# A change to a kernel

A Trainium2 kernel in Tile. Each change is traced through the code before it is run; then its result is given, and at the end why.

## The inputs

From the reference program:

~~~python
kernel_name = 'mk_seq_preln_d1_jaxref_r4_3aadac'
_drawn_inputs = setup_inputs
def setup_inputs(seed: int=0):
    np.random.seed(seed)
    _w = jnp.asarray
    def _L0_attn_setup():
        import jax, jax.numpy as jnp
        import numpy as np
        B, S, D = (4, 256, 512)
        H, G = (16, 2)
        HD = D // H
        def rotate_half(x):
            x1, x2 = (x[..., :x.shape[-1] // 2], x[..., x.shape[-1] // 2:])
            return jnp.concatenate([-x2, x1], axis=-1)
        key = jax.random.key(seed)
        ks = jax.random.split(key, 9)
        scale = 0.02
        return {'x': jax.random.normal(ks[0], (B, S, D), jnp.float32), 'wq': jax.random.normal(ks[1], (D, D), jnp.float32) * scale, 'bq': jnp.zeros((D,), jnp.float32), 'wk': jax.random.normal(ks[2], (D, G * HD), jnp.float32) * scale, 'bk': jnp.zeros((G * HD,), jnp.float32), 'wv': jax.random.normal(ks[3], (D, G * HD), jnp.float32) * scale, 'bv': jnp.zeros((G * HD,), jnp.float32), 'wo': jax.random.normal(ks[4], (D, D), jnp.float32) * scale, 'bo': jnp.zeros((D,), jnp.float32)}
    _L0_attn_in = _L0_attn_setup()
    def _L0_ffn_setup():
        import jax, jax.numpy as jnp
        import numpy as np
        E4M3_MAX = 448.0
        def _quant_e4m3(t):
            amax = jnp.max(jnp.abs(t)).astype(jnp.float32)
            scale = jnp.maximum(amax / E4M3_MAX, 1e-12)
            fp8 = (t.astype(jnp.float32) / scale).astype(jnp.float8_e4m3fn)
            return (fp8, scale)
        def _scaled_mm(a_fp8, b_fp8, sa, sb):
            acc = jnp.matmul(a_fp8.astype(jnp.float32), b_fp8.astype(jnp.float32))
            return (acc * (sa * sb)).astype(jnp.bfloat16)
        key = jax.random.key(seed)
        k1, k2 = jax.random.split(key)
        x = jax.random.normal(k1, (4, 512, 512), dtype=jnp.bfloat16)
        weight = (jax.random.normal(k2, (512, 512), dtype=jnp.bfloat16) * 0.02).astype(jnp.bfloat16)
        return {'x': x, 'weight': weight}
    _L0_ffn_in = _L0_ffn_setup()
    _d = {'L0_attn_x': _L0_attn_in['x'], 'L0_attn_wq': _L0_attn_in['wq'], 'L0_attn_bq': _L0_attn_in['bq'], 'L0_attn_wk': _L0_attn_in['wk'], 'L0_attn_bk': _L0_attn_in['bk'], 'L0_attn_wv': _L0_attn_in['wv'], 'L0_attn_bv': _L0_attn_in['bv'], 'L0_attn_wo': _L0_attn_in['wo'], 'L0_attn_bo': _L0_attn_in['bo'], 'L0_ffn_weight': _L0_ffn_in['weight']}
    _x0 = _d['L0_attn_x']
    _d['L0_attn_x'] = jax.random.normal(jax.random.fold_in(jax.random.key(seed), 1), (2, 2048, 512), dtype=_x0.dtype)
    del _x0
    return _d
def setup_inputs(seed=0):
    import zlib
    import numpy as np
    out = dict(_drawn_inputs(seed))
    spreads = {'L0_attn_bq': (0.0, 0.8),
     'L0_attn_bk': (0.0, 0.8),
     'L0_attn_bv': (0.0, 0.1),
     'L0_attn_bo': (0.0, 0.1)}
    factors = {'L0_attn_wq': 8.0, 'L0_attn_wk': 8.0, 'L0_attn_wv': 8.0}
    for name, (base, spread) in spreads.items():
        noise = np.random.default_rng([zlib.crc32(name.encode()), seed]).standard_normal(out[name].shape)
        drawn = base * np.exp(spread * noise) if base else spread * noise
        out[name] = jnp.asarray(drawn.astype(out[name].dtype))
    for name, factor in factors.items():
        out[name] = (out[name] * factor).astype(out[name].dtype)
    return out
~~~

## The kernel

This version passes the check below. Lines that stand in the diff are not repeated here, as marked.

~~~python
from contextlib import ExitStack
import concourse.bass as bass
import concourse.tile as tile
from concourse import bass_isa, mybir
from concourse._compat import with_exitstack
from concourse.masks import make_identity
F32 = mybir.dt.float32
F32R = mybir.dt.float32r
BF16 = mybir.dt.bfloat16
U32 = mybir.dt.uint32
AF = mybir.ActivationFunctionType
ALU = mybir.AluOpType
AX = mybir.AxisListType
P = 128
HEADS = 16
GROUPS = 2
HD = 32
TB = 512
NT = TB // P
EPS = 1e-5
E4M3_MAX = 448.0
@with_exitstack
def preln_attn_fp8_ffn_kernel(
    ctx: ExitStack,
    tc: tile.TileContext,
    x: bass.AP,
    wq: bass.AP,
    bq: bass.AP,
    wk: bass.AP,
    bk: bass.AP,
    wv: bass.AP,
    bv: bass.AP,
    wo: bass.AP,
    bo: bass.AP,
    w_ffn: bass.AP,
    cos_t: bass.AP,
    sin_t: bass.AP,
    rot_t: bass.AP,
    out: bass.AP,
):
    nc = tc.nc
    B, S, D = x.shape
    NB = S // TB
    NTS = S // P
    NKB = S // TB
    DC = D // P
    NBLK = B * NB
# ... lines 48 to 71 stand in the diff
        t = xpool.tile([P, NT, D], F32, tag="x", name=f"x_{name}_{n}")
        nc.sync.dma_start(t, x_in[n])
        return t
    x0 = load_x(0, "kv")
    wk_sb = const.tile([P, DC, KD], F32, tag="wk", name="wk_sb")
    nc.scalar.dma_start(wk_sb, wk.rearrange("(c p) n -> p c n", p=P))
    wv_sb = const.tile([P, DC, KD], F32, tag="wv", name="wv_sb")
    nc.scalar.dma_start(wv_sb, wv.rearrange("(c p) n -> p c n", p=P))
    rot_sb = const.tile([P, P], F32, tag="rot", name="rot_sb")
    nc.scalar.dma_start(rot_sb, rot_t)
    wq_sb = const.tile([P, DC, D], F32, tag="wq", name="wq_sb")
    nc.scalar.dma_start(wq_sb, wq.rearrange("(c p) n -> p c n", p=P))
    bq_sb = const.tile([P, DC], F32, tag="bq", name="bq_sb")
    bk_sb = const.tile([KD, 1], F32, tag="bk", name="bk_sb")
    with nc.allow_non_contiguous_dma(reason="biases onto partitions"):
        nc.scalar.dma_start(bq_sb, bq.rearrange("(c p) -> p c", p=P))
        nc.scalar.dma_start(bk_sb, bk.rearrange("(p o) -> p o", o=1))
    bv_sb = const.tile([P, KD], F32, tag="bv", name="bv_sb")
    nc.scalar.dma_start(bv_sb, bv.partition_broadcast(P))
    wo_sb = const.tile([P, DC, D], F32, tag="wo", name="wo_sb")
    nc.scalar.dma_start(wo_sb, wo.rearrange("(c p) n -> p c n", p=P))
    bo_sb = const.tile([P, D], F32, tag="bo", name="bo_sb")
    nc.scalar.dma_start(bo_sb, bo.partition_broadcast(P))
    ident = const.tile([P, P], F32, tag="ident", name="ident")
    make_identity(nc, ident)
    ident_bf = const.tile([P, P], BF16, tag="ident_bf", name="ident_bf")
    nc.vector.tensor_copy(ident_bf, ident)
    neg_half = const.tile([P, NT], F32, tag="neg_half", name="neg_half")
    nc.gpsimd.memset(neg_half, -0.5)
    ones = const.tile([P, HD], F32, tag="ones", name="ones")
    nc.gpsimd.memset(ones, 1.0)
    sel = const.tile([P, 4, P], F32R, tag="sel", name="sel")
# ... lines 104 to 121 stand in the diff
        nc.gpsimd.tensor_tensor(rstd, var, neg_half, ALU.pow)
    def quantized_scale(amax, scale, inv):
        whole = small.tile([P, 1], F32, tag="whole", name="whole")
        nc.gpsimd.partition_all_reduce(whole, amax, P, bass_isa.ReduceOp.max)
        nc.vector.tensor_scalar(scale, whole, 1.0 / E4M3_MAX, 1e-12, ALU.mult, ALU.max)
        nc.vector.reciprocal(inv, scale)
    def round_e4m3(dst, v, magic):
        nc.vector.tensor_scalar(
            magic.bitcast(U32), v.bitcast(U32), 0x7F800000, None, ALU.bitwise_and
        )
        nc.vector.tensor_scalar(magic, magic, 2.0**-6, 1.5 * 2.0**20, ALU.max, ALU.mult)
        nc.gpsimd.tensor_tensor(v, v, magic, ALU.add)
        nc.vector.tensor_tensor(dst, v, magic, ALU.subtract)
# ... lines 135 to 141 stand in the diff
    rstd1 = const.tile([P, NBLK, NT], F32, tag="rstd1", name="rstd1")
    def load_tables(n):
        blk = n % NB
        csb = cs.tile([P, 2, TB], F32, tag="cs", name=f"cs_{n}")
        nc.sync.dma_start(csb[:, 0, :], cos_t[:, blk * TB : (blk + 1) * TB])
# ... lines 147 to 153 stand in the diff
                xt[:, i, :],
                mean1[:, n, i : i + 1],
                rstd1[:, n, i : i + 1],
# ... lines 157 to 170 stand in the diff
        yield
        r = bank(f"r_{name}")
        nc.tensor.matmul(r[:rows], rot_sb[:rows, :rows], q[:rows], start=True, stop=True)
        u = t2(f"u_{name}")
        nc.vector.tensor_tensor(u[:rows], r[:rows], csb[:rows, 1, :], ALU.mult)
        nc.gpsimd.tensor_tensor(q[:rows], q[:rows], csb[:rows, 0, :], ALU.mult)
# ... lines 177 to 183 stand in the diff
        kS[0, g] = key_tile("kS", 0, g)
        dkS[0, g] = key_tile("dkS", 0, g)
        for b in range(1, B):
            for what, far in (("kS", kS_far), ("dkS", dkS_far)):
                far[b, g] = dram.tile(
                    [P, S], F32, tag=f"{what}_far_{b}_{g}", name=f"{what}_far_{b}_{g}"
                )
    def fetch_keys(what, b, g):
        near, far = (kS, kS_far) if what == "kS" else (dkS, dkS_far)
        near[b, g] = key_tile(what, b, g)
        nc.sync.dma_start(near[b, g].bitcast(F32), far[b, g])
    def project_kv(n, xt=None):
        b, blk = divmod(n, NB)
        if xt is None:
            xt = load_x(n, "kv")
            yield
            yield
        csb = load_tables(n)
        yield from layernorm_stats(xt, mean1[:, n, :], rstd1[:, n, :], f"1_{n}")
        yield
        xnT = wide.tile([P, DC, TB], F32, tag="xnT", name=f"xnT_kv_{n}")
        yield from normalized(n, xt, xnT, f"kv_{n}")
# ... lines 206 to 224 stand in the diff
                nc.tensor.matmul(
                    pv[:, :KD],
                    xnT[:, c, i * P : (i + 1) * P],
                    wv_sb[:, c, :],
                    start=(c == 0),
                    stop=(c == DC - 1),
                )
            nc.vector.tensor_tensor(
                vX[b][:, blk * NT + i, :, :],
                pv[:, :KD].rearrange("p (g d) -> p g d", g=GROUPS),
# ... lines 235 to 249 stand in the diff
                    part = (lo if r >= 2 else hi)[g * HD : (g + 1) * HD, :].bitcast(F32)
                    rows = slice(r * HD, (r + 1) * HD)
                    if b == 0:
                        nc.sync.dma_start(near[b, g][rows, cols].bitcast(F32), part)
                    else:
# ... lines 255 to 332 stand in the diff
    amax2 = const.tile([P, NBLK * NT], F32, tag="amax2", name="amax2")
    y_far = [
        dram.tile([P, NT, D], F32, tag=f"y_far_{n}", name=f"y_far_{n}") for n in range(NBLK)
# ... lines 336 to 357 stand in the diff
        yield from layernorm_stats(xt, mean2[:, n, :], rstd2[:, n, :], f"2_{n}")
        yield
        for i in range(NT):
            t = t2(f"xn2_{n}_{i}")
            nc.vector.tensor_scalar(
                t,
                xt[:, i, :],
                mean2[:, n, i : i + 1],
                rstd2[:, n, i : i + 1],
                ALU.subtract,
                ALU.mult,
            )
            nc.vector.tensor_reduce(
                amax2[:, n * NT + i : n * NT + i + 1], t, AX.X, ALU.max, apply_absolute_value=True
            )
            yield
    w_scale = const.tile([P, 1], F32, tag="w_scale", name="w_scale")
    wT = const.tile([P, DC, D], BF16, tag="wT", name="wT")
    def prepare_weight():
        w = [w2.tile([P, D], BF16, tag="w2", name=f"w_ffn_{o}") for o in range(DC)]
        wmax = small.tile([P, DC], F32, tag="wmax", name="wmax")
        w_rows = w_ffn.rearrange("(c p) k -> c p k", p=P)
        for o in range(DC):
            nc.sync.dma_start(w[o], w_rows[o])
        yield
        yield
        for o in range(DC):
# ... lines 385 to 390 stand in the diff
        quantized_scale(wmax1, w_scale, inv)
        yield
        for o in range(DC):
            v = t2(f"w_scaled_{o}")
            nc.vector.tensor_scalar(v, w[o], inv, None, ALU.mult)
            magic = t2(f"w_magic_{o}")
# ... lines 397 to 403 stand in the diff
            yield
# ... lines 405 to 440 stand in the diff
                next(queue[0])
# ... lines 442 to 570 stand in the diff
    x_inv = small.tile([P, 1], F32, tag="x_inv", name="x_inv")
    quantized_scale(xmax, x_scale, x_inv)
    y_scale = small.tile([P, 1], F32, tag="y_scale", name="y_scale")
    nc.vector.tensor_tensor(y_scale, x_scale, w_scale, ALU.mult)
    for n in range(NBLK):
        yt = wide.tile([P, NT, D], F32, tag="attn", name=f"y_{n}", bufs=2)
        nc.sync.dma_start(yt, y_far[n])
        for half in range(NT // 2):
            v = ppool.tile([P, 2, D], F32, tag="p", name=f"v8_{n}_{half}")
            magic = ppool.tile([P, 2, D], F32, tag="p", name=f"magic_{n}_{half}")
            xq = ppool.tile([P, 2, D], BF16, tag="p", name=f"xq_{n}_{half}")
            for h in range(2):
                i = 2 * half + h
                nc.vector.tensor_scalar(
                    v[:, h, :],
                    yt[:, i, :],
                    mean2[:, n, i : i + 1],
                    rstd2[:, n, i : i + 1],
                    ALU.subtract,
                    ALU.mult,
                )
            nc.vector.tensor_scalar(v, v, x_inv, None, ALU.mult)
            round_e4m3(xq, v, magic)
            for h in range(2):
                i = 2 * half + h
                tp = ps_s.tile([P, DC, P], BF16, tag="s", name=f"xtp_{n}_{i}")
                for c in range(DC):
# ... lines 598 to 604 stand in the diff
                    )
                y = w2.tile([P, D], BF16, tag="w2", name=f"y_{n}_{i}")
                nc.scalar.activation(y, py, AF.Copy, scale=y_scale)
                nc.gpsimd.tensor_tensor(yt[:, i, :], yt[:, i, :], y, ALU.add)
        nc.sync.dma_start(y_out[n], yt)
_INS = [
    "L0_attn_x",
    "L0_attn_wq",
    "L0_attn_bq",
    "L0_attn_wk",
    "L0_attn_bk",
    "L0_attn_wv",
    "L0_attn_bv",
    "L0_attn_wo",
    "L0_attn_bo",
    "L0_ffn_weight",
]
_OUTS = [((2, 2048, 512), "float32")]
def _tables(seq):
    import numpy as np
    exponent = np.arange(0, HD, 2, dtype=np.float32) / np.float32(HD)
    inv_freq = np.float32(1.0) / np.power(np.float64(2500), exponent).astype(np.float32)
    freqs = np.outer(inv_freq, np.arange(seq, dtype=np.float32)).astype(np.float32)
    freqs = np.tile(freqs, (P // (HD // 2), 1))
    rot = np.zeros((P, P), np.float32)
    for m in range(P):
        lower = m % HD < HD // 2
        rot[m + HD // 2 if lower else m - HD // 2, m] = -1.0 if lower else 1.0
    return {"cos": np.cos(freqs), "sin": np.sin(freqs), "rot": rot}
def kernel(**inputs):
    import numpy as _np
    import concourse.bacc as _bacc
    import concourse.tile as _tile
    from concourse import mybir as _mybir
    from concourse.bass_utils import run_bass_kernel_spmd as _run
    nc = _bacc.Bacc("TRN2", target_bir_lowering=False, num_devices=1)
    arrays, args = {}, []
    given = {name: inputs[name] for name in _INS}
    given.update(_tables(inputs["L0_attn_x"].shape[1]))
    for name, a in given.items():
        a = _np.ascontiguousarray(a)
        arrays[f"in_{name}_dram"] = a
        args.append(nc.dram_tensor(f"in_{name}_dram", a.shape, _mybir.dt.from_np(a.dtype), kind="ExternalInput").ap())
    for i, (shape, dtype) in enumerate(_OUTS):
        dt = _mybir.dt.from_np(_np.dtype(dtype))
        args.append(nc.dram_tensor(f"out_{i}_dram", shape, dt, kind="ExternalOutput").ap())
    with _tile.TileContext(nc) as tc:
        preln_attn_fp8_ffn_kernel(tc, *args)
    r = _run(nc, [arrays], core_ids=[0])
    return r.results[0]["out_0_dram"]
~~~

## The check

Each version is built for the chip and then run in the instruction-level simulator with its race detector on. The run must end, and the outputs must be finite and agree with the reference within bounds. A version can fail by a data race, a semaphore race, a deadlock, NaN or inf, wrong values, a read of memory that it has not written, or a refusal by the build. The simulator fills memory that was never written with NaN and refuses most reads of bytes that still belong to an earlier tile. Tile gives a tile its slot at its first write; tiles of one tag take their slots in the order in which the code first writes them, while other ready work may be reordered; a deadlock over slots is found when the kernel is built. The race detector takes semaphore waits and drains, with what follows from them, as order. Queue order serves between TensorE's matmuls and transposes, except in the row-tile case below; on another engine it does not order a compute instruction's write after an earlier compute instruction's read, whatever the distance. It also counts as data races, when nothing orders them, two engines on one PSUM bank and 32-partition quadrant, reads included; two matmuls from different row tiles of one tiling mode into one bank and quadrant; and two Pool instructions in which different Q7 cores both read or both write the same 16 partitions, the cores being counted from each operand's start partition. A wait on an engine's compute instruction covers its earlier compute instructions. Most reads of SBUF or PSUM bytes last written under another tensor's name are refused, padding included.

## Change 1, to the kernel above

~~~diff
--- before.py
+++ after.py
@@ -48,24 +48,41 @@
     QUADS = HEADS // 4
     KD = GROUPS * HD
     SCALE = 1.0 / HD
+    HB = 256
+    HT = HB // P
+    HALVES = TB // HB
+    ROUND = 4
+    ROUNDS = NTS // ROUND
+    LEAD = 3
     const = ctx.enter_context(tc.tile_pool(name="const", bufs=1))
     xpool = ctx.enter_context(tc.tile_pool(name="x", bufs=2))
     keys = ctx.enter_context(tc.tile_pool(name="keys", bufs=1))
     wide = ctx.enter_context(tc.tile_pool(name="wide", bufs=1))
-    ppool = ctx.enter_context(tc.tile_pool(name="p", bufs=6))
-    papool = ctx.enter_context(tc.tile_pool(name="pa", bufs=2))
+    ppool = ctx.enter_context(tc.tile_pool(name="p", bufs=8))
+    papool = ctx.enter_context(tc.tile_pool(name="pa", bufs=3))
     w2 = ctx.enter_context(tc.tile_pool(name="w2", bufs=6))
     cs = ctx.enter_context(tc.tile_pool(name="cs", bufs=1))
     small = ctx.enter_context(tc.tile_pool(name="small", bufs=4))
     dram = ctx.enter_context(tc.tile_pool(name="dram", bufs=1, space=bass.MemoryType.DRAM))
+    ps_t = ctx.enter_context(tc.tile_pool(name="ps_t", bufs=1, space=bass.MemoryType.PSUM))
     ps_s = ctx.enter_context(tc.tile_pool(name="ps_s", bufs=2, space=bass.MemoryType.PSUM))
-    ps_t = ctx.enter_context(tc.tile_pool(name="ps_t", bufs=2, space=bass.MemoryType.PSUM))
     ps_av = ctx.enter_context(tc.tile_pool(name="ps_av", bufs=1, space=bass.MemoryType.PSUM))
-    ps_sum = ctx.enter_context(tc.tile_pool(name="ps_sum", bufs=1, space=bass.MemoryType.PSUM))
+    ps_work = ctx.enter_context(tc.tile_pool(name="ps_work", bufs=1, space=bass.MemoryType.PSUM))
     def t2(name, dtype=F32):
         return w2.tile([P, TB], dtype, tag="w2", name=name)
-    def bank(name):
-        return ps_s.tile([P, TB], F32, tag="s", name=name)
+    spread = [0]
+    def bank(name, dtype=F32):
+        shape = [P, TB * 4 // mybir.dt.size(dtype)] if dtype != F32 else [P, TB]
+        if attending[0]:
+            return ps_work.tile(shape, dtype, tag="work", name=name)
+        spread[0] += 1
+        kind = spread[0] % 4
+        if kind < 2:
+            return ps_t.tile([P, TB], F32, tag="EO"[kind], name=name)
+        if kind == 2:
+            return ps_work.tile([P, TB], F32, tag="work", name=name)
+        return ps_av.tile([P, TB], F32, tag="av", name=name)
+    attending = [False]
     x_in = x.rearrange("b (n t p) d -> (b n) p t d", t=NT, p=P)
     y_out = out.rearrange("b (n t p) d -> (b n) p t d", t=NT, p=P)
     def load_x(n, name):
@@ -104,18 +121,16 @@
     nc.gpsimd.memset(sel.bitcast(F32), 0.0)
     for j in range(4):
         nc.gpsimd.memset(sel[j * HD : j * HD + 2, j, :].bitcast(F32), -1.0)
-    mrows = []
-    for k in range(2):
-        t = const.tile([P, TB], F32R, tag=f"mrow{k}", name=f"mrow{k}")
-        nc.gpsimd.memset(t.bitcast(F32), 0.0)
-        mrows.append(t)
+    mrow = const.tile([P, HB], F32R, tag="mrow", name="mrow")
+    nc.gpsimd.memset(mrow.bitcast(F32), 0.0)
     def layernorm_stats(src, mean, rstd, name):
         stats = small.tile([P, NT, 6], F32, tag="stats", name=f"stats_{name}")
         mv = small.tile([P, NT, 2], F32, tag="mv", name=f"mv_{name}")
         for i in range(NT):
             nc.vector.bn_stats(stats[:, i, :], src[:, i, :])
             nc.vector.bn_aggr(mv[:, i, :], stats[:, i, :])
-            yield
+            if i % 2:
+                yield
         var = small.tile([P, NT], F32, tag="var", name=f"var_{name}")
         nc.vector.tensor_scalar(var, mv[:, :, 1], EPS, None, ALU.add)
         nc.vector.tensor_copy(mean, mv[:, :, 0])
@@ -135,7 +150,7 @@
     def halves(src, rows, name):
         hi = t2(f"hi_{name}", F32R)
         lo = t2(f"lo_{name}", F32R)
-        nc.gpsimd.tensor_copy(hi[:rows], src)
+        nc.scalar.copy(hi[:rows], src)
         nc.gpsimd.tensor_tensor(lo[:rows], src, hi[:rows].bitcast(F32), ALU.subtract)
         return hi, lo
     mean1 = const.tile([P, NBLK, NT], F32, tag="mean1", name="mean1")
@@ -147,7 +162,7 @@
         nc.sync.dma_start(csb[:, 1, :], sin_t[:, blk * TB : (blk + 1) * TB])
         return csb
     def normalized(n, xt, xnT, name):
-        for i in range(NT):
+        def normalize(i):
             xn = t2(f"xn_{name}_{i}")
             nc.vector.tensor_scalar(
                 xn,
@@ -157,14 +172,24 @@
                 ALU.subtract,
                 ALU.mult,
             )
-            yield
+            return xn
+        xn = normalize(0)
+        yield
+        for i in range(NT):
+            ahead = normalize(i + 1) if i + 1 < NT else None
             tp = bank(f"tp_{name}_{i}")
             for c in range(DC):
                 nc.tensor.transpose(tp[:, c * P : (c + 1) * P], xn[:, c * P : (c + 1) * P], ident)
             nc.scalar.copy(
                 xnT[:, :, i * P : (i + 1) * P], tp.rearrange("p (c t) -> p c t", c=DC)
             )
-        yield
+            xn = ahead
+            yield
+    def product(dst, lhs, rhs):
+        for c in range(DC):
+            nc.tensor.matmul(dst, lhs(c), rhs(c), start=(c == 0), stop=(c == DC - 1))
+            if c < DC - 1:
+                yield
     def rope(dst, src, bias, rows, csb, name):
         q = t2(f"q_{name}")
         nc.scalar.activation(q[:rows], src[:rows], AF.Identity, bias=bias)
@@ -177,7 +202,7 @@
         nc.gpsimd.tensor_tensor(dst, u[:rows], q[:rows], ALU.add)
         yield
     kS, dkS, kS_far, dkS_far, vX = {}, {}, {}, {}, {}
-    k_before = {}
+    kx = const.tile([KD, HB + TB], F32, tag="kx", name="kx")
     def key_tile(what, b, g):
         return keys.tile([P, S], F32R, tag=f"{what}{g}", name=f"{what}_{b}_{g}")
     for g in range(GROUPS):
@@ -206,19 +231,12 @@
         if b not in vX:
             vX[b] = wide.tile([P, NTS, GROUPS, HD], F32, tag="vX", name=f"vX_{b}", bufs=2)
         pk = bank(f"pk_{n}")
-        for c in range(DC):
-            nc.tensor.matmul(
-                pk[:KD], wk_sb[:, c, :], xnT[:, c, :], start=(c == 0), stop=(c == DC - 1)
-            )
-        kx = wide.tile([KD, P + TB], F32, tag="kx", name=f"kx_{n}")
+        yield from product(pk[:KD], lambda c: wk_sb[:, c, :], lambda c: xnT[:, c, :])
         if blk == 0:
-            nc.gpsimd.memset(kx[:, :P], 0.0)
+            nc.gpsimd.memset(kx[:, :HB], 0.0)
         else:
-            nc.gpsimd.tensor_copy(kx[:, :P], k_before.pop(b))
-        yield from rope(kx[:, P:], pk, bk_sb, KD, csb, f"k_{n}")
-        if blk < NB - 1:
-            k_before[b] = small.tile([KD, P], F32, tag="k_before", name=f"k_before_{n}", bufs=1)
-            nc.gpsimd.tensor_copy(k_before[b], kx[:, TB:])
+            nc.gpsimd.tensor_copy(kx[:, :HB], kx[:, TB:])
+        yield from rope(kx[:, HB:], pk, bk_sb, KD, csb, f"k_{n}")
         for i in range(NT):
             pv = bank(f"pv_{n}_{i}")
             for c in range(DC):
@@ -235,15 +253,14 @@
                 bv_sb.rearrange("p (g d) -> p g d", g=GROUPS),
                 ALU.add,
             )
-            if i % 2:
-                yield
+            yield
         cols = slice(blk * TB, (blk + 1) * TB)
         for what, near, far in (("k", kS, kS_far), ("dk", dkS, dkS_far)):
             if what == "k":
-                src = kx[:, P:]
+                src = kx[:, HB:]
             else:
                 src = t2(f"dk_{n}")[:KD]
-                nc.gpsimd.tensor_tensor(src, kx[:, P:], kx[:, :TB], ALU.subtract)
+                nc.gpsimd.tensor_tensor(src, kx[:, HB:], kx[:, :TB], ALU.subtract)
             hi, lo = halves(src, KD, f"{what}_{n}")
             for g in range(GROUPS):
                 for r in range(4):
@@ -255,78 +272,74 @@
                         nc.sync.dma_start(far[b, g][rows, cols], part)
             yield
     q_raw = {}
-    def project_q(n, xt=None):
-        if xt is None:
-            xt = load_x(n, "q")
-            csb = load_tables(n)
-            yield
-            yield
-        else:
-            csb = load_tables(n)
+    def project_q(n):
+        xt = load_x(n, "q")
+        csb = load_tables(n)
+        yield
+        yield
         xnT = wide.tile([P, DC, TB], F32, tag="xnT", name=f"xnT_q_{n}")
         yield from normalized(n, xt, xnT, f"q_{n}")
         q = wide.tile([P, QUADS, TB], F32, tag="q", name=f"q_{n}", bufs=2)
         for m in range(QUADS):
             pq = bank(f"pq_{n}_{m}")
-            for c in range(DC):
-                nc.tensor.matmul(
-                    pq,
-                    wq_sb[:, c, m * P : (m + 1) * P],
-                    xnT[:, c, :],
-                    start=(c == 0),
-                    stop=(c == DC - 1),
-                )
-                if c == 1:
-                    yield
+            yield from product(
+                pq, lambda c, m=m: wq_sb[:, c, m * P : (m + 1) * P], lambda c: xnT[:, c, :]
+            )
             yield from rope(q[:, m, :], pq, bq_sb[:, m : m + 1], P, csb, f"q_{n}_{m}")
         q_raw[n] = q
-    units = [(n, quad) for n in range(NBLK) for quad in range(QUADS)]
+    quads = [(n, quad) for n in range(NBLK) for quad in range(QUADS)]
+    units = [(k, half) for k in range(len(quads)) for half in range(HALVES)]
     qst = {}
-    def stack_queries(u):
-        n, quad = units[u]
+    def stack_queries(k):
+        n, quad = quads[k]
         hi, lo = halves(q_raw[n][:, quad, :], P, f"q_{n}_{quad}")
-        qst[u] = []
+        qst[k] = []
         for j in range(4):
-            t = wide.tile([P, TB], F32R, tag=f"qst{j}", name=f"qst_{u}_{j}", bufs=3)
+            t = wide.tile([P, TB], F32R, tag=f"qst{j}", name=f"qst_{k}_{j}", bufs=2)
             for r in range(4):
                 part = (lo if r % 2 else hi)[j * HD : (j + 1) * HD, :].bitcast(F32)
                 nc.sync.dma_start(t[r * HD : (r + 1) * HD, :].bitcast(F32), part)
-            qst[u].append(t)
-    def group(u):
-        return units[u][1] // (QUADS // GROUPS)
-    parts = {}
-    def scores_for_maxima(u, order):
-        b = units[u][0] // NB
-        part = small.tile([P, NT, 4, NKB], F32, tag="part", name=f"part_{u}", bufs=2)
-        parts[u] = part
-        for i, kb, j in order:
-            s = bank(f"s_{u}_{i}_{kb}_{j}")
-            nc.tensor.matmul(
-                s,
-                qst[u][j][:, i * P : (i + 1) * P],
-                kS[b, group(u)][:, kb * TB : (kb + 1) * TB],
-                start=True,
-                stop=True,
-            )
-            nc.vector.tensor_reduce(part[:, i, j, kb : kb + 1], s, AX.X, ALU.max)
-            yield
+            qst[k].append(t)
+    def batch(k):
+        return quads[k][0] // NB
+    def group(k):
+        return quads[k][1] // (QUADS // GROUPS)
+    def scores_for_maxima():
+        for u, (k, half) in enumerate(units):
+            part = small.tile([P, HT, 4, NKB], F32, tag="part", name=f"part_{u}", bufs=3)
+            for i in range(HT):
+                for kb in range(NKB):
+                    for j in range(4):
+                        s = ps_s.tile([P, TB], F32, tag="s", name=f"s_{u}_{i}_{kb}_{j}")
+                        at = (half * HT + i) * P
+                        nc.tensor.matmul(
+                            s,
+                            qst[k][j][:, at : at + P],
+                            kS[batch(k), group(k)][:, kb * TB : (kb + 1) * TB],
+                            start=True,
+                            stop=True,
+                        )
+                        nc.vector.tensor_reduce(part[:, i, j, kb : kb + 1], s, AX.X, ALU.max)
+                        if j == 1:
+                            yield u
+                    if (i, kb) == (HT - 1, NKB - 1):
+                        mview = mrow.rearrange("p (i j r) -> p i j r", i=HT, j=4)
+                        mx = small.tile([P, HT, 4], F32, tag="mx", name=f"mx_{u}")
+                        nc.vector.tensor_reduce(mx, part, AX.X, ALU.max)
+                        nc.vector.tensor_copy(mview[:, :, :, 0], mx)
+                        nc.vector.tensor_tensor(
+                            mview[:, :, :, 1], mx, mview[:, :, :, 0].bitcast(F32), ALU.subtract
+                        )
+                    yield u
     maxima = {}
     def gather_maxima(u):
-        mrow = mrows[u % 2]
-        mview = mrow.rearrange("p (i j r) -> p i j r", i=NT, j=4)
-        mx = small.tile([P, NT, 4], F32, tag="mx", name=f"mx_{u}")
-        nc.vector.tensor_reduce(mx, parts.pop(u), AX.X, ALU.max)
-        nc.vector.tensor_copy(mview[:, :, :, 0], mx)
-        nc.vector.tensor_tensor(
-            mview[:, :, :, 1], mx, mview[:, :, :, 0].bitcast(F32), ALU.subtract
-        )
         tp = bank(f"mtp_{u}")
-        for i in range(NT):
+        for i in range(HT):
             nc.tensor.transpose(
                 tp[:, i * P : (i + 1) * P], mrow[:, i * P : (i + 1) * P].bitcast(F32), ident
             )
-        mT = wide.tile([P, TB], F32R, tag="mT", name=f"mT_{u}")
-        nc.scalar.copy(mT, tp)
+        mT = wide.tile([P, HB], F32R, tag="mT", name=f"mT_{u}")
+        nc.scalar.copy(mT, tp[:, :HB])
         maxima[u] = mT
     mean2 = const.tile([P, NBLK, NT], F32, tag="mean2", name="mean2")
     rstd2 = const.tile([P, NBLK, NT], F32, tag="rstd2", name="rstd2")
@@ -336,22 +349,14 @@
     ]
     def finish_block(n, attn):
         xt = load_x(n, "res")
-        for _ in range(9):
+        for _ in range(2):
             yield
         for i in range(NT):
             nc.gpsimd.tensor_tensor(xt[:, i, :], xt[:, i, :], bo_sb, ALU.add)
-        for i in range(NT):
             po = bank(f"po_{n}_{i}")
-            for c in range(DC):
-                nc.tensor.matmul(
-                    po,
-                    attn[:, c, i * P : (i + 1) * P],
-                    wo_sb[:, c, :],
-                    start=(c == 0),
-                    stop=(c == DC - 1),
-                )
-                if c == 1:
-                    yield
+            yield from product(
+                po, lambda c, i=i: attn[:, c, i * P : (i + 1) * P], lambda c: wo_sb[:, c, :]
+            )
             nc.vector.tensor_tensor(xt[:, i, :], po, xt[:, i, :], ALU.add)
             yield
         nc.sync.dma_start(y_far[n], xt)
@@ -385,6 +390,7 @@
             nc.vector.tensor_reduce(
                 wmax[:, o : o + 1], w[o], AX.X, ALU.max, apply_absolute_value=True
             )
+            yield
         wmax1 = small.tile([P, 1], F32, tag="wmax1", name="wmax1")
         nc.vector.tensor_reduce(wmax1, wmax, AX.X, ALU.max)
         inv = const.tile([P, 1], F32, tag="winv", name="winv")
@@ -397,7 +403,7 @@
             round_e4m3(w[o], v, magic)
             yield
             yield
-            tp = ps_s.tile([P, DC, P], BF16, tag="s", name=f"wtp_{o}")
+            tp = ps_work.tile([P, DC, P], BF16, tag="work", name=f"wtp_{o}")
             for c in range(DC):
                 nc.tensor.transpose(tp[:, c, :], w[o][:, c * P : (c + 1) * P], ident_bf)
             nc.scalar.copy(wT[:, :, o * P : (o + 1) * P], tp)
@@ -405,36 +411,19 @@
     def run(steps):
         for _ in steps:
             pass
-    straight = [(i, kb, j) for kb in range(NKB) for i in range(NT) for j in range(4)]
-    by_rows = [(i, kb, j) for i in range(NT) for kb in range(NKB) for j in range(4)]
     run(project_kv(0, x0))
     run(project_q(0))
     stack_queries(0)
-    stack_queries(1)
-    first = scores_for_maxima(0, straight)
     for n in range(1, NB):
         run(project_kv(n))
-        for _ in range(NT * 4):
-            next(first)
-    run(first)
+    stack_queries(1)
+    scores = scores_for_maxima()
+    for _ in range(HT * NKB * 2):
+        next(scores)
     gather_maxima(0)
-    attns = {}
+    attending[0] = True
     queue = []
-    closing = []
     attn_of = {}
-    def enqueue(u):
-        n, quad = units[u]
-        blk = n % NB
-        if quad == 0 and n > 0:
-            queue.append(finish_block(n - 1, attn_of.pop(n - 1)))
-        if quad == 1 and n + 1 < NBLK:
-            queue.append(project_q(n + 1))
-        if n < NB and (u % 4 == 2 or u == 0) and u != NB * QUADS - 2:
-            later = NB + (0 if u == 0 else u // 4 + 1)
-            if later < NBLK:
-                queue.append(project_kv(later))
-        if u == NB * QUADS + 6:
-            queue.append(prepare_weight())
     def work():
         while queue:
             try:
@@ -442,129 +431,146 @@
                 return
             except StopIteration:
                 queue.pop(0)
-    def finish_heads(u, attn, av, sums):
-        n, quad = units[u]
-        nc.scalar.copy(attn[:, quad, :], av)
-        yield
-        yield
-        yield
-        inv = t2(f"inv_{u}")
-        nc.scalar.copy(inv, sums)
-        yield
-        for k in range(4):
-            piece = slice(k * P, (k + 1) * P)
-            nc.vector.reciprocal(inv[:, piece], inv[:, piece])
-            yield
-        nc.gpsimd.tensor_tensor(attn[:, quad, :], attn[:, quad, :], inv, ALU.mult)
-    behind = []
-    clock = 0
-    def values(u, kc, probs, av):
-        g = group(u)
-        b = units[u][0] // NB
-        for j in range(4):
-            nc.tensor.matmul(
-                av[j * HD : (j + 1) * HD, :],
-                vX[b][:, kc, g, :],
-                probs[j // 2][:, j % 2, :],
-                start=(kc == 0),
-                stop=(kc == NTS - 1),
-                tile_position=(0, j * HD),
-            )
-    def add_sums(kc, pair, sums):
-        for j in range(4):
-            nc.tensor.matmul(
-                sums[j * HD : (j + 1) * HD, :],
-                ones,
-                pair[j // 2][:, j % 2, :],
-                start=(kc == 1),
-                stop=(kc == NTS - 1),
-                tile_position=(0, j * HD),
-            )
+    def enqueue(u):
+        k, half = units[u]
+        n, quad = quads[k]
+        if half == 0 and quad == 0:
+            if n + 1 < NBLK:
+                queue.append(project_q(n + 1))
+            if NB + n < NBLK:
+                queue.append(project_kv(NB + n))
+            if n == NB:
+                queue.append(prepare_weight())
+        if half == 0:
+            if k + 1 < len(quads) and k + 1 not in qst:
+                while quads[k + 1][0] not in q_raw:
+                    work()
+                stack_queries(k + 1)
+            b = batch(k)
+            if b + 1 < B and n == (b + 1) * NB - 1:
+                if quad == 2:
+                    fetch_keys("kS", b + 1, 0)
+                    fetch_keys("dkS", b + 1, 0)
+            if b > 0 and n == b * NB and quad == 0:
+                fetch_keys("kS", b, 1)
+                fetch_keys("dkS", b, 1)
     finishing = []
-    for u, (n, quad) in enumerate(units):
-        b = n // NB
-        if quad == 0:
-            attn_of[n] = wide.tile([P, QUADS, TB], F32, tag="attn", name=f"attn_{n}", bufs=2)
-        enqueue(u)
-        if b + 1 < B:
-            left = (b + 1) * NB * QUADS - u
-            if left == 3:
-                fetch_keys("kS", b + 1, 0)
-            elif left == 2:
-                fetch_keys("dkS", b + 1, 0)
-            elif left == 1:
-                fetch_keys("kS", b + 1, 1)
-        if b > 0 and u == b * NB * QUADS:
-            fetch_keys("dkS", b, 1)
-        steps = scores_for_maxima(u + 1, by_rows) if u + 1 < len(units) else iter(())
-        g = group(u)
-        av = ps_av.tile([P, TB], F32, tag="av", name=f"av_{u}")
-        sums = ps_sum.tile([P, TB], F32, tag="sum", name=f"sums_{u}")
-        T = [ps_t.tile([P, 2, TB], F32, tag="t", name=f"T_{u}_{h}") for h in range(2)]
-        for j in range(4):
-            nc.tensor.matmul(
-                T[j // 2][:, j % 2, :], sel[:, j, :], maxima[u], start=True, stop=True
-            )
-        probs_before = None
-        for kc in range(NTS):
-            next(steps, None)
-            next(steps, None)
-            if kc in (0, 4, 8, 12):
-                next(steps, None)
-            probs = []
-            for h in range(2):
-                for j in range(2 * h, 2 * h + 2):
-                    nc.tensor.matmul(
-                        T[h][:, j % 2, :],
-                        dkS[b, g][:, kc * P : (kc + 1) * P],
-                        qst[u][j],
-                        start=False,
-                        stop=True,
-                        skip_group_check=True,
-                    )
-                p = ppool.tile([P, 2, TB], F32, tag="p", name=f"p_{u}_{kc}_{h}")
-                nc.scalar.activation(p, T[h], AF.Exp, scale=SCALE)
-                probs.append(p)
-            next(steps, None)
-            next(steps, None)
-            if kc == NTS - 1:
-                run(steps)
-                if u + 1 < len(units):
-                    gather_maxima(u + 1)
-            else:
-                if kc == 8 and u + 2 < len(units):
-                    while units[u + 2][0] not in q_raw:
+    def finish_heads(u, avs):
+        k, half = units[u]
+        n, quad = quads[k]
+        both = w2.tile([P, 2, HB], F32, tag="w2", name=f"both_{u}")
+        nc.scalar.copy(both, avs)
+        yield
+        for c in range(HB // P):
+            piece = both[:, 1, c * P : (c + 1) * P]
+            nc.vector.reciprocal(piece, piece)
+            yield
+        nc.gpsimd.tensor_tensor(
+            attn_of[n][:, quad, half * HB : (half + 1) * HB], both[:, 0, :], both[:, 1, :], ALU.mult
+        )
+        if quad == QUADS - 1 and half == HALVES - 1:
+            queue.append(finish_block(n, attn_of.pop(n)))
+    def step_finishing():
+        for f in list(finishing):
+            if next(f, "end") == "end":
+                finishing.remove(f)
+    def columns(u, chunks, probs, pairs, avs):
+        k, half = units[u]
+        for kc, p in zip(chunks, probs):
+            for j in range(4):
+                nc.tensor.matmul(
+                    avs[j * HD : (j + 1) * HD, 0, :],
+                    vX[batch(k)][:, kc, group(k), :],
+                    p[:, j, :],
+                    start=(kc == 0),
+                    stop=(kc == NTS - 1),
+                    tile_position=(0, j * HD),
+                    skip_group_check=True,
+                )
+        for i, pa in enumerate(pairs):
+            for j in range(4):
+                nc.tensor.matmul(
+                    avs[j * HD : (j + 1) * HD, 1, :],
+                    ones,
+                    pa[:, j, :],
+                    start=False,
+                    stop=(chunks[-1] == NTS - 1 and i == len(pairs) - 1),
+                    tile_position=(0, j * HD),
+                    skip_group_check=True,
+                )
+    def add_pair(u, kc, a, b):
+        pa = papool.tile([P, 4, HB], F32, tag="pa", name=f"pa_{u}_{kc}")
+        nc.gpsimd.tensor_tensor(pa, a, b, ALU.add)
+        return pa
+    def close_round(before):
+        u, r, chunks, probs, pairs = before
+        if r == 0:
+            avs_of[u] = ps_av.tile([P, 2, HB], F32, tag="av", name=f"avs_{u}")
+        columns(u, chunks, probs, pairs, avs_of[u])
+        if r == ROUNDS - 1:
+            f = finish_heads(u, avs_of.pop(u))
+            next(f)
+            finishing.append(f)
+    avs_of = {}
+    before = None
+    with tc.manual_schedule():
+        for _ in range(LEAD):
+            next(scores)
+        for u, (k, half) in enumerate(units):
+            n, quad = quads[k]
+            if half == 0 and quad == 0:
+                attn_of[n] = wide.tile(
+                    [P, QUADS, TB], F32, tag="attn", name=f"attn_{n}", bufs=2
+                )
+            enqueue(u)
+            banks = [
+                ps_t.tile([P, 4, HB], F32, tag="EO"[parity], name=f"T_{u}_{parity}")
+                for parity in range(2)
+            ]
+            for r in range(ROUNDS):
+                chunks = list(range(r * ROUND, (r + 1) * ROUND))
+                probs, pairs = [], []
+                for slot, kc in enumerate(chunks):
+                    T = banks[kc % 2]
+                    if kc < 2:
+                        for j in range(4):
+                            nc.tensor.matmul(
+                                T[:, j, :],
+                                sel[:, j, :],
+                                maxima[u],
+                                start=(j % 2 == 0),
+                                stop=True,
+                                skip_group_check=True,
+                            )
+                    for j in range(4):
+                        nc.tensor.matmul(
+                            T[:, j, :],
+                            dkS[batch(k), group(k)][:, kc * P : (kc + 1) * P],
+                            qst[k][j][:, half * HB : (half + 1) * HB],
+                            start=False,
+                            stop=True,
+                            skip_group_check=True,
+                        )
+                    p = ppool.tile([P, 4, HB], F32, tag="p", name=f"p_{u}_{kc}")
+                    nc.scalar.activation(p, T, AF.Exp, scale=SCALE)
+                    probs.append(p)
+                    next(scores, None)
+                    step_finishing()
+                    if slot == 1:
+                        pairs.append(add_pair(u, kc, *probs[:2]))
+                    if slot in (1, 2) or (slot == 3 and n < NB):
                         work()
-                    stack_queries(u + 2)
-                work()
-            for item in [f for f in behind if f[0] <= clock]:
-                item[1]()
-                behind.remove(item)
-            behind.append((clock + 1, lambda a=(u, kc, probs, av): values(*a)))
-            if kc % 2:
-                pair = []
-                for h in range(2):
-                    pa = papool.tile([P, 2, TB], F32, tag="pa", name=f"pa_{u}_{kc}_{h}")
-                    nc.gpsimd.tensor_tensor(pa, probs_before[h], probs[h], ALU.add)
-                    pair.append(pa)
-                behind.append((clock + 3, lambda a=(kc, pair, sums): add_sums(*a)))
-            probs_before = probs
-            for f in list(finishing):
-                if f[0] <= clock and next(f[1], "end") == "end":
-                    finishing.remove(f)
-            clock += 1
-        finishing.append((clock, finish_heads(u, attn_of[n], av, sums)))
-    while behind or finishing:
-        for item in [f for f in behind if f[0] <= clock]:
-            item[1]()
-            behind.remove(item)
-        for f in list(finishing):
-            if f[0] <= clock and next(f[1], "end") == "end":
-                finishing.remove(f)
-        clock += 1
-    while queue:
-        work()
-    run(finish_block(NBLK - 1, attn_of.pop(NBLK - 1)))
+                    if r == ROUNDS - 1 and slot == 3 and u + 1 < len(units):
+                        gather_maxima(u + 1)
+                if before is not None:
+                    close_round(before)
+                pairs.append(add_pair(u, kc, *probs[2:]))
+                before = (u, r, chunks, probs, pairs)
+        close_round(before)
+        while finishing:
+            step_finishing()
+        while queue:
+            work()
     xmax = small.tile([P, 1], F32, tag="xmax", name="xmax")
     nc.vector.tensor_reduce(xmax, amax2, AX.X, ALU.max)
     x_scale = small.tile([P, 1], F32, tag="x_scale", name="x_scale")
@@ -598,7 +604,7 @@
                     nc.tensor.transpose(tp[:, c, :], xq[:, h, c * P : (c + 1) * P], ident_bf)
                 xqT = w2.tile([P, DC, P], BF16, tag="w2", name=f"xqT_{n}_{i}")
                 nc.scalar.copy(xqT, tp)
-                py = ps_t.tile([P, D], F32, tag="t", name=f"py_{n}_{i}")
+                py = ps_t.tile([P, D], F32, tag="EO"[i % 2], name=f"py_{n}_{i}")
                 for c in range(DC):
                     nc.tensor.matmul(
                         py, xqT[:, c, :], wT[:, c, :], start=(c == 0), stop=(c == DC - 1)
~~~

### Trace

1. The diff, in order.
 - Constants and pools: `HB=256`, `ROUND=4`, `LEAD=3`. `p` goes 6→8 and `pa` 2→3. PSUM has `ps_t` tags E and O, `ps_s` 2, `ps_av` 1, `ps_work` 1. `bank()` uses "work" only, once `attending[0]` is set.
 - `mrow` is one const tile. `layernorm_stats` has fewer yields. `halves` copies on ScalarE.
 - `normalized` runs one tile ahead. `product` yields between matmuls.
 - `kx` is a const tile with a 256-column history, and `k_before` goes.
 - `project_q`, `stack_queries` (qst bufs 3→2), the scores generator, `gather_maxima`, `finish_block` and `prepare_weight` change.
 - The main loop is rewritten inside `tc.manual_schedule()`, with av and sums sharing a bank. The tail uses tags E and O.

2. PSUM space. `T` is [P,4,256] F32, 4 KiB, two banks. E and O take 4, `ps_s` 2, av 1, work 1: 8 banks of 8. It fits exactly.

3. SBUF growth. `p` +8 KiB, `pa` +4, qst −8 (four tags, one 2 KiB buffer fewer each), mrow −3, mT −1, kx +0.5, k_before −0.5. The net is about zero, and no overflow follows.

4. Are T's accumulation bits right? `start=(j % 2 == 0)`: j=0 clears the first bank and writes columns 0..255; j=1 has no start and finds clear bits, so it overwrites. j=2 and j=3 do the same in the second bank. The Trainium skill's PSUM page gives this idiom (first_mm only on the first matmul of that bank and quadrant, later groups on disjoint columns). Chunks 0 and 1 start E and O; chunk kc adds `dkS[kc]` to what kc−2 left. `dk = kx[:, HB:] - kx[:, :TB]` is a difference over 256 columns, two chunks, and the history is zeroed for blk 0. It telescopes to the key of chunk kc. For blk>0, `kx[:, TB:]` is columns 512..767, the last 256. Right.

5. The shared av bank. `columns` starts only at kc==0, each j clearing its own 32-partition quadrant, and the sums in the second half have `start=False`. At round 0 all four kc are issued before any sum, so the first sum overwrites. No row tiles differ (K=128). Closed.

6. Slots of `p`, `pa` and av in code order. A round makes 4 `p` while `before` holds 4: 8 of 8, released by `close_round`. `pa`: two of `before` and one new make 3; the fourth comes after the close. `avs_u` is first written at the end of round 1 of u, and `avs_{u-1}` is copied out at the end of round 0. These pools suit exactly the written order.

7. Maxima. Each unit has 2·4·2 = 16 yields. The prologue takes 16, and `mrow` is written before the last. With LEAD 3, unit 1 is complete after 13 more steps and 3 of unit 2 follow; `gather_maxima(1)` reads unit 1's row. Unit u+2's row is 13 steps into the next unit. `qst` for k+1 is stacked at half 0, when k−1 has no more readers. Closed.

8. Does `fetch_keys` at block 3, quad 2 come after `project_kv(7)` wrote `far`? By then 4 units × 12 `work()` calls = 48. `project_q(4)` has 2+5+4·(3+2) = 27 yields; `project_kv(7)` has 2+2+1+5+3+2+4+2 = 21. The sum is 48, and the last yield follows the last DMA. It is just in time. The earlier queue drains: at least 96 calls per block against about 73 yields.

9. The "work" tag has one slot. Who holds it across a yield? `product` yields after c=0, 1, 2 with `pq` partly accumulated, and its reader (the rope activation) comes after c=3. What else writes "work" between? `gather_maxima(u + 1)` calls `bank(f"mtp_{u}")` at `r == ROUNDS - 1 and slot == 3`, outside the queue. Where is the queue at those points?
 - `project_q(1)`: yields 1..7 hold nothing (load and normalization). m=0: 8, 9, 10 hold `pq`, and 11, 12 do not. m=1: 13..15 hold. m=2: 18..20 hold. m=3: 23, 24, 25 hold, and 26, 27 do not.
 - Unit 0 (n=0<NB) makes 3 calls × 4 rounds = 12. At `gather_maxima(1)` the position is yield 12, free.
 - Unit 1 makes 12 more: yield 24, held. `enqueue` adds no calls in units 0 and 1, since `k + 1` = 1 is already in `qst`.

10. So at the end of unit 1, `pq_1_3` has had its c=0 and c=1 matmuls, and its c=2, c=3 and the activation are written later, from unit 2's `work()`. `gather_maxima(2)` transposes into `mtp_2`, which needs the only "work" slot. The release of `pq_1_3` waits for its last accessor. On TensorE, in written order, the transposes stand before c=2. They wait for the release, the release waits for the activation, and the activation for c=3, behind the transposes. That is a cycle.

11. Could the scheduler move c=2 and c=3 ahead of the transposes? In ordinary scheduling they are ready work and could go first. The loop is under `tc.manual_schedule()`, whose name and the pools sized in step 6 point to the written order; its implementation is not printed. Block 1 meets the same position (24 calls into `project_q(2)`).

12. A second place: `w2` has six slots. `prepare_weight` holds four `w`, then takes `v` and `magic`. `finish_heads` holds `both` across several steps. Where they coincide, a seventh is wanted and the release is written later. Possible, but after step 10's point.

13. Remaining places. ScalarE reads and writes SBUF in `halves`. GpSimd takes no PSUM operand. `finish_block` writes `xt` per i after its add. `wT` and `y_far` are written before the tail. None of these fails.

14. Weighing. Arithmetic and bank bits hold. The fault is the single "work" slot, held by `pq_1_3` across `gather_maxima(2)`, a cycle on the written order that the build would find. The doubt is only whether the manual schedule keeps that order. The forecast is a deadlock over slots.

Verdict before the run: it deadlocks (chance of passing: 33 in 100).

### Result

The version deadlocked.

~~~text
DeadlockException: Deadlock detected!
Tile pa_1_15_1599 (needed by I-1600, InstTensorTensor from kernel.py::503) is waiting for a slot of tag 'pa' of pool 'pa' (bufs=3); all of that tag's slots are held by pa_1_11_1504, pa_1_13_1535, pa_1_9_1449.
Tile mtp_2_1570 (needed by I-1571, InstMatmult from kernel.py::338) is waiting for a slot of tag 'work' of pool 'ps_work' (bufs=1); all of that tag's slots are held by pq_1_3_1555.
If the tiles on a line above must be live at the same time, raise bufs= for their tag or give some of them another tag.
  line 657, in kernel: with _tile.TileContext(nc) as tc:
~~~

## Trying a fix

Steps 9 and 10: `mtp_2` (I-1571) waits on `pq_1_3`. The `pa_1_15` line follows: `close_round` stands behind those transposes. `mtp` needs a tag with a slot free at that point, as one never held across a yield has: "s". Step 12's overlap also occurs, with `both_35`, at `prepare_weight`'s o=0; here `v` is made to wait for `finishing`.

~~~diff
--- before.py
+++ after.py
@@ -334,5 +334,5 @@
     maxima = {}
     def gather_maxima(u):
-        tp = bank(f"mtp_{u}")
+        tp = ps_s.tile([P, TB], F32, tag="s", name=f"mtp_{u}")
         for i in range(HT):
             nc.tensor.transpose(
@@ -398,4 +398,6 @@
         yield
         for o in range(DC):
+            while finishing:
+                yield
             v = t2(f"w_scaled_{o}")
             nc.vector.tensor_scalar(v, w[o], inv, None, ALU.mult)
~~~

Every `s` tile has its reader written before the next yield, so `mtp` always gets a slot. Unpatched, call 35 of block 4 falls in unit 36, round 1, slot 1: four `w`, `both_35`, `v` and `magic` make seven for six slots. The wait moves it to slot 2. A seventh buffer would take SBUF from about 207 to 209 KiB of 208. The main risk is a race or wrong value that the deadlock hid. Chance of passing: 80 in 100.

The patched version passed the check.

The run shows that with both hunks the deadlock is gone and the check finds no other fault; the patched version was not run on a chip. It cures the fault. A score tile may now wait for the copy out of `mtp`, and `prepare_weight` resumes one call later. The `finishing` wait rests on a count, because no run tested either hunk alone.

## Why change 1 failed

The rule, from the message and the code, is that where each engine keeps the written order, one slot cannot serve two tiles if the last use of the first stands behind the first write of the second in an engine's queue, or waits for an instruction that does.

Before the change `bank()` took tag "s" of `ps_s` with two slots. One `pq` held across a yield left the other for `mtp`. The change gave both one slot.

On a chip. The build stops while the instructions are being ordered, so no program exists and nothing reaches a chip.

The trace in hindsight. The forecast of a deadlock was right. Steps 9 and 10 decided it, and the holder and waiter that they name are those of the message.

Step 11 left open whether `manual_schedule` keeps written order; the result bears out that it did here. Step 6's count of `pa` agrees with the three holders named.

Step 12 left the `w2` doubt at "Possible". Counted, it coincides: 27 yields of `project_q(5)` and 7 of `prepare_weight` put `v` and `magic` of o=0 at call 35, while `both` awaits its multiply at slot 2. No run showed that overlap alone; the patched version avoids it by waiting for `finishing`.

To carry over. When generator steps are interleaved in a fixed written order, list which tiles of each tag are unfinished at every yield. Then count the calls up to each other place that takes the same tag, in another generator or outside them, and compare the tiles live there with the tag's slots.
